# A change to a kernel

A Trainium2 kernel in raw Bass. Each change is traced through the code before it is run; then its result is given, and at the end why.

## The inputs

The reference program's inputs, by name, type and shape:

~~~text
x: float32 [2048, 256]
adj: float32 [2048, 2048]
L0_gnn_weight: float32 [256, 256]
L0_gnn_bias: float32 [256]
L0_gnn_node_w: float32 [256, 1]
L0_gnn_edge_w: float32 [256, 256]
L1_gnn_W_sa: float32 [256, 256]
L1_gnn_a_sa: float32 [1, 512]
L1_gnn_W_gcnb: float32 [256, 256]
L1_gnn_b_gcnb: float32 [256]
L1_gnn_Wa: float32 [1, 512]
L1_gnn_ba: float32 [1]
L1_gnn_Wb: float32 [1, 512]
L1_gnn_bb: float32 [1]
L2_gnn_weight: float32 [256, 256]
L3_gnn_W1: float32 [256, 512]
L3_gnn_b1: float32 [512]
L3_gnn_W2: float32 [512, 512]
L3_gnn_b2: float32 [512]
L3_gnn_W3: float32 [512, 256]
L3_gnn_b3: float32 [256]
~~~

## The kernel

This version passes the check below. Parts that the changes do not touch are left out, as marked.

~~~python
from contextlib import ExitStack
import numpy as np
import concourse.bass as bass
from concourse import mybir
F32 = mybir.dt.float32
F32R = mybir.dt.float32r
BF16 = mybir.dt.bfloat16
F16 = mybir.dt.float16
ALU = mybir.AluOpType
ACT = mybir.ActivationFunctionType
AX_X = mybir.AxisListType.X
RMAX = bass.bass_isa.ReduceOp.max
RADD = bass.bass_isa.ReduceOp.add
HI, LO = 0, 1
class Chain:
    def __init__(self, eng, sem):
        self.eng, self.sem, self.base, self.n = eng, sem, 0, 0
    def link(self, ins):
        ins.then_inc(self.sem, 1)
        self.n += 1
        self.eng.wait_ge(self.sem, self.base + self.n)
    def enter(self, i, per_round):
        self.start, self.per_round = self.base + self.n, per_round
        self.base, self.n = i * per_round + self.start, 0
    def leave(self, rounds):
        assert self.n == self.per_round, (self.n, self.per_round)
        self.base, self.n = self.start + rounds * self.per_round, 0
def wait_from(eng, sem, value):
    if not isinstance(value, int) or value > 0:
        eng.wait_ge(sem, value)
def pause(eng, turns):
    eng.sem_inc(turns, 1)
def tile(tensor, t):
    return tensor[:, bass.ds(t, 1), :].rearrange("p a d -> p (a d)")
def build(nc, x_in, adj_in, w0_in, b0_in, node_in, edge_in, wsa_in, asa_in, wg_in, bg_in,
          wa_in, ba_in, wb_in, bb_in, wl2_in, W1_in, b1_in, W2_in, b2_in, W3_in, b3_in, out):
    N, D = x_in.shape
    HID = W1_in.shape[1]
    P = 128
    T = N // P
    KD = D // P
    KH = HID // P
    CB = 512
    B = N // CB
    TB = CB // P
    HALF = N // 2
    BIG = 2.0 ** 53
    FAR = 1.0e38
    EPS = 1e-5
    SLOPE = 0.01
    XS = 2048.0
    TOP = 16384.0
    RE = 6
    DEEP = RE // 2
    AB = 4
    PAIRS = T // 2
    G_BANK = (6, 7, 4, 5)
    AGG_TILES = (4, 3, 3, 2, 2, 2)
    AHEAD = 3
    STORED = T - TB
    ORDER = [t for k in range(TB) for t in (STORED + k, 3 * k, 3 * k + 1, 3 * k + 2)]
    ROW_BANK = (2, 3, 0, 1)
    P0 = [(what, b, f) for what, b in (("turn", 0), ("turn", 1), ("h", 0), ("turn", 2), ("h", 1), ("turn", 3), ("h", 2),
                                       ("h", 3)) for f in range(KD)]
    P0_SUP = len(P0)
    P0_GROUPS = P0_SUP + T
    TURNS, GROUP, KEPT = T // 2, 4 * KD * P, 3
    LATER_LOADED = {9: 4}
    PLACES = 75
    SUMMED = {t: t - 2 if t < TB - 1 else t - 3 for t in range(2, T) if t != TB - 1}
    HIGH_ROUND = {T - 4: range(0, 2), T - 3: range(2, 6), T - 2: range(6, 10)}
    LOW_ROUND = {T - 2: range(0, 4), T - 1: range(4, 9)}
    TURN_BANK = (4, 5, 6, 6, 6, 7, 6, 6)
    AGG_EARLY = 8
    AGG_FIRST = (2, 2, 1, 1, 1, 1)
    assert HID == CB and N == 2 * 8 * P
    def kept_banks(t):
        return range(max(TB, t + 1) // TB, B) if t < T - 1 else ()
    def banks_kept(t, last):
        return sum(len(kept_banks(r)) for r in range(t)) + sum(c <= last for c in kept_banks(t))
    def kept_places():
        until, first_at = [0] * PLACES, {}
        for r in range(T - 1):
            for c in kept_banks(r):
                tiles = range(max(TB * c, r + 1), TB * c + TB)
                at = next(s for s in range(PLACES) if len(until[s:s + len(tiles)]) == len(tiles)
                          and all(last <= r for last in until[s:s + len(tiles)]))
                until[at:at + len(tiles)] = tiles
                first_at[r, c] = at
        return first_at
    KEPT_FIRST = kept_places()
    assert [KEPT_FIRST[0, c] for c in range(1, B)] == [TB * c - TB for c in range(1, B)]
    def kept_at(t, c):
        return KEPT_FIRST[t, c // TB] + c - max(c // TB * TB, t + 1)
    def w_tiles(w):
        return w.rearrange("(k p) n -> p k n", p=P)
    def vec_row(v):
        return v.rearrange("(a n) -> a n", a=1).to_broadcast([P, v.shape[0]])
    ctx = ExitStack()
    with ctx:
        def sb(stack, name, shape, dt=F32):
            return stack.enter_context(nc.sbuf_tensor(name, shape, dt))
        def pair(stack, name, shape, dt=F32R):
            return [sb(stack, name + n, shape, dt) for n in ("_hi", "_lo")]
        def sem(name):
            return ctx.enter_context(nc.semaphore(name))
        before = ExitStack()
# ... lines 108 to 111 left out
        before = ExitStack()
# ... lines 113 to 118 left out
        before = ExitStack()
        adjb = sb(before, "adjb", [P, AB, N], BF16)
        before.close()
        x16 = sb(ctx, "x16", [P, 2, T, D], F16)
        ident = sb(ctx, "ident", [P, P])
        identb = sb(ctx, "identb", [P, P], F16)
# ... lines 125 to 143 left out
        ROOM_B = KD * (2 * D + 6)
        adjf = sb(ctx, "adjf", [P, ROOM_B + KD * (D + 4) + 2 * D])
        room = adjf[:, :]
        def in_room(first, *shape):
            flat = room[:, first:first + int(np.prod(shape))]
            return flat.rearrange("p (a b) -> p a b", a=shape[0]) if len(shape) == 2 else flat
# ... lines 150 to 155 left out
        ROW_AT = {t: t % 2 if t >= 2 * TB else 0 for t in range(TB, T)}
        def rows_at(k, last):
            return sum(ROW_AT[t] == k for t in range(TB, last + 1))
# ... lines 159 to 178 left out
        Z = sb(lay0, "Z", [P, T])
# ... lines 180 to 189 left out
        def PT(part, t):
            return turned_2[:, part, :, :] if t % 3 == 2 else turned[:, t % 3 * 2 + part, :, :]
# ... lines 192 to 197 left out
        H = pair(lay1, "H", [P, T, D + 2])
# ... lines 199 to 223 left out
        F = sb(w3, "F", [P, T, D])
# ... lines 225 to 229 left out
        G = sb(lay23, "G", [P, T + AHEAD, HID])
        lay23.close()
        lay123.close()
        ps = ctx.enter_context(nc.psum_tensor("ps", [P, 8, CB], F32))
        def bank(n, cols=CB):
            return ps[:, n, 0:cols]
        def agg_bank(layer, b, f):
            return 4 + f + (2 * (b % 2) if layer else 0)
        def bank16(n):
            return ps[:, n, :].bitcast(F16)
        def turned16(t, part, k):
            q = (t % 2 * 2 + part) * KD + k
            return xT16[:, t // 2 % KEPT, q * P:(q + 1) * P]
        def adj(b, jt):
            return adjT[:, bass.ds(b, 1), jt, :].rearrange("p a c -> p (a c)")
        def g16(t, part, c0=0, cols=HID):
            slot = t if t < STORED else t + AHEAD
            return G[:, slot, :].bitcast(F16)[:, part * HID + c0:part * HID + c0 + cols]
        f16 = x16[:, :, :, :].rearrange("p a t d -> p (a t d)").rearrange("p (t c) -> p t c", t=T)
        x_first, x_landed = sem("x_first"), [sem(f"x_landed{c}") for c in range(B)]
        we_landed, we_ready = sem("we_landed"), sem("we_ready")
# ... lines 251 to 265 left out
        p_hi, p_lo, sup_hi, sup_lo = sem("p_hi"), sem("p_lo"), sem("sup_hi"), sem("sup_lo")
        PT_landed = [sem(f"PT_landed{part}") for part in (HI, LO)]
        pv_mm, pv_read, xb_ready = sem("pv_mm"), sem("pv_read"), sem("xb_ready")
        y_normed = sem("y_normed")
# ... lines 270 to 274 left out
        conv_hi, conv_lo = sem("conv_hi"), sem("conv_lo")
# ... lines 276 to 293 left out
        CREDITS = {"act": ((h_f, 2), (r_copied, 2), (relu_ready, TB)), "dve": ((h_lo, 2), (r_maxed, 2), (y2_ready, 2))}
# ... lines 295 to 297 left out
        def _(sp):
# ... lines 299 to 316 left out
            def turn_adj(t):
                sp.wait_ge(adj_landed[t], 16)
                sp.dma_start_transpose(adjT[:, 0, :, t * P:(t + 1) * P], adjb[:, t, :]).then_inc(adjT_landed[t], 16)
            def turn_later(t):
                k = ROW_AT[t]
                sp.wait_ge(row_landed[k], 16 * rows_at(k, t))
                sp.dma_start_transpose(adjT[:, t // TB, :, t % TB * P:(t % TB + 1) * P], rowb[k]) \
                    .then_inc(row_turned[k], 16)
            def turn_p(t, part):
                sp.wait_ge((p_hi, p_lo)[part], 2 * t + 2)
                wait_from(sp, pv_mm, t - 2)
                sp.dma_start_transpose(PT(part, t), (ph, pl)[part][:, :]).then_inc(PT_landed[part], 16)
# ... lines 329 to 354 left out
            with sp.Fori(0, T // 2) as i:
                for u in range(2):
                    sp.wait_ge(y_normed, 3 * T + 2 * i + u + 1)
                    sp.dma_start(out[bass.ds((2 * i + u) * P, P), :], ob[:, u, :]).then_inc(o_stored[u], 16)
            for u in range(2):
                sp.wait_ge(o_stored[u], 16 * (T // 2))
        @block.gpsimd
        def _(pool):
# ... lines 363 to 371 left out
            def norm_factor(m, u):
                pool.wait_ge(var_ready, m + 1)
                own.link(nc.gpsimd.tensor_tensor(rstd[:, u, 0:1], mv[:, u, 1:2], epsc[:, :], ALU.add))
                nc.gpsimd.tensor_tensor(rstd[:, u, 1:2], rstd[:, u, 0:1], mhalf[:, 0:1], ALU.pow) \
                    .then_inc(rstd_ready, 1)
            def bias_x(t, u, used):
                wait_from(pool, used, t - 1)
                nc.gpsimd.tensor_tensor(xb[:, u, :], tile(x, t), brow[:, :], ALU.add).then_inc(xb_ready, 1)
            def load_adj(t):
                if t >= AB:
                    if t < AB + TB:
                        pool.wait_ge(adjT_landed[t % AB], 16)
                    pool.wait_ge(fill_ready, t - AB + 1)
                nc.gpsimd.dma_start(adjb[:, t % AB, :], adj_in[t * P:(t + 1) * P, :]).then_inc(adj_landed[t % AB], 16)
# ... lines 386 to 401 left out
            def load_later(t):
                k = ROW_AT[t]
                if t == TB:
                    pool.wait_ge(w16_ready, 1)
                elif rows_at(k, t) == 1:
                    pool.wait_ge(p1_mm, TURNS)
                    pool.wait_ge(w_ready, 2)
                else:
                    pool.wait_ge(row_turned[k], 16 * (rows_at(k, t) - 1))
                nc.gpsimd.dma_start(rowb[k], adj_in[t * P:(t + 1) * P, :]).then_inc(row_landed[k], 16)
            def conv_high(t):
                pool.wait_ge(y_normed, t + 1)
                nc.gpsimd.tensor_scalar(x16[:, HI, t, :], x[:, t, :], XS, None, ALU.mult).then_inc(conv_hi, 1)
            for t in range(T):
                norm_factor(t, t % 2)
# ... lines 417 to 426 left out
            def own_tile(b, k):
                return adjT[:, b, b * TB + k, k * P:(k + 1) * P]
            def add_diagonal(b):
                pool.wait_ge(tm_ready, 2 * PAIRS * (b + 1))
                pool.wait_ge(agg_mm, KD * (b + 1))
                for k in range(TB):
                    nc.gpsimd.tensor_tensor(own_tile(b, k), own_tile(b, k), identb[:, :], ALU.add).then_inc(diag_added, 1)
            def take_diagonal(b):
                pool.wait_ge(agg_mm, KD * (B + b + 1))
                for k in range(TB):
                    nc.gpsimd.tensor_tensor(own_tile(b, k), own_tile(b, k), identb[:, :], ALU.subtract) \
                        .then_inc(diag_gone, 1)
# ... lines 439 to 482 left out
        def _(pe):
            mm = nc.tensor.matmul
            def project(to, s, cols, w, width, tiles=None):
                tiles = tiles or range(KD)
                for k in tiles:
                    for a, b in ((HI, HI), (HI, LO), (LO, HI)):
                        ins = mm(to, s[a][:, k, cols], w[b][:, k, 0:width],
                                 start=(k == 0 and (a, b) == (HI, HI)),
                                 stop=(k == tiles[-1] and a == LO))
                return ins
# ... lines 493 to 537 left out
            def weighted(t):
                u = t % 2
                wait_from(pe, pv_read, t - 1)
                for part in (HI, LO):
                    pe.wait_ge(PT_landed[part], 16 * (t + 1))
                for jt in range(T):
                    if t == 0 and jt % TB == 0:
                        pe.wait_ge(sup_lo, jt // TB + 1)
                    for part, c0 in ((HI, 0), (HI, D), (LO, 0)):
                        ins = mm(bank(6 + u, D), PT(part, t)[:, jt, :], sup[:, jt, c0:c0 + D],
                                 start=(jt == 0 and (part, c0) == (HI, 0)), stop=(jt == T - 1 and part == LO))
                ins.then_inc(pv_mm, 1)
# ... lines 550 to 563 left out
            def turn16(g):
                to = TURN_BANK[g]
                pe.wait_ge(conv_lo, 2 * g + 2)
                if g == 0:
                    pe.wait_ge(w16_ready, 1)
                if g == 2:
                    pe.wait_ge(pv_read, T - 1)
                if g == 5:
                    pe.wait_ge(pv_read, T)
                if to in TURN_BANK[:g]:
                    pe.wait_ge(t16_read, max(n for n in range(g) if TURN_BANK[n] == to) + 1)
                for i in range(2):
                    for part in (HI, LO):
                        for k in range(KD):
                            q = (2 * i + part) * KD + k
                            ins = nc.tensor.transpose(bank16(to)[:, q * P:(q + 1) * P],
                                                      x16[:, part, 2 * g + i, k * P:(k + 1) * P], identb[:, :])
                ins.then_inc(t16_mm, 1)
            def project16(g):
                if g == 0:
                    pe.wait_ge(w16_ready, 1)
                    pe.wait_ge(e_read, 2 * T)
                if g >= 2:
                    pe.wait_ge(p1_hi, 2 * g - 2)
                    pe.wait_ge(p1_lo, 2 * g - 2)
                    pe.wait_ge(ex_made, g - 1)
                pe.wait_ge(t16_read, g + 1)
                for t in (2 * g, 2 * g + 1):
                    for k in range(KD):
                        for p, q in ((HI, HI), (HI, LO), (LO, HI)):
                            ins = mm(bank(t % 4, D + 4), turned16(t, p, k), w16[:, q, k, :],
                                     start=(k == 0 and (p, q) == (HI, HI)), stop=(k == KD - 1 and p == LO))
                ins.then_inc(p1_mm, 1)
            def left_row(b):
                pe.wait_ge(ex_made, 2 * b + 2)
                if b == 0:
                    pe.wait_ge(t16_read, 6)
                if b == 2:
                    pe.wait_ge(t16_read, TURNS)
                if b % 2:
                    pe.wait_ge(sl_read, (b + 1) // 2)
                for k in range(TB):
                    ins = nc.tensor.transpose(ps[:, 6 if b == 2 else 7, k * P:(k + 1) * P],
                                              ex[:, b * TB + k, 1:2].to_broadcast([P, P]), ident[:, :])
                ins.then_inc(sl_mm, 1)
            def aggregate_tiles(layer, b, f, jts):
                for jt in jts:
# ... lines 611 to 615 left out
                            wait_from(pe, agg_lo, (n - 1 if n <= B else n - 2) * KD + f + 1)
                    if f == 0 and isinstance(b, int) and b == 0:
                        pe.wait_ge(conv_lo, layer * T + jt + 1)
                    for part in (HI, LO):
                        ins = mm(bank(agg_bank(layer, b, f)), x16[:, part, jt, f * P:(f + 1) * P],
                                 adj(b, jt), start=(jt == 0 and part == HI),
                                 stop=(jt == T - 1 and part == LO))
                    if jt == T - 1:
                        ins.then_inc(agg_mm, 1)
            def aggregate(layer, b, f):
                aggregate_tiles(layer, b, f, range(T))
            def agg_early(*jts):
                for jt in jts:
                    if jt == 0:
                        pe.wait_ge(t16_read, 2)
                        for k in range(AB):
                            pe.wait_ge(adjT_landed[k], 16)
                    for f in range(KD):
                        aggregate_tiles(0, 0, f, (jt,))
            weighted(T - 3)
            turn16(0)
            turn16(1)
            weighted(T - 2)
            project16(0)
            weighted(T - 1)
            for g in range(1, TURNS - 1):
                turn16(g + 1)
                project16(g)
                agg_early(g - 1)
                if g == 4:
                    left_row(0)
            project16(TURNS - 1)
            agg_early(TURNS - 2, TURNS - 1)
            left_row(1)
            def attend(b, pair):
                pe.wait_ge(es_lo, b * PAIRS + pair + 1)
                for jt in (2 * pair, 2 * pair + 1):
                    for k in range(TB):
                        if jt == 0 and b:
                            pe.wait_ge(z_ready, (b - 1) * TB + k + 1)
                        for p, q in ((HI, HI), (HI, LO), (LO, HI)):
                            ins = mm(bank(k, D + 2), es[p][:, (b * T + jt) % RE, k * P:(k + 1) * P], H[q][:, jt, :],
                                     start=(jt == 0 and (p, q) == (HI, HI)), stop=(jt == T - 1 and p == LO))
                ins.then_inc(e_used, 1)
            def neighbours(b):
                pe.wait_ge(agg_lo, (b + 1) * KD)
                for k in range(TB):
                    project(bank(G_BANK[k], D + 2), agg, slice(k * P, (k + 1) * P), wgs, D + 2).then_inc(g_mm, 1)
            def block1(b):
                first, tiles = (0, AGG_TILES) if b else (AGG_EARLY, AGG_FIRST)
                wait_from(pe, g_ev, b * TB)
                if b:
# ... lines 668 to 688 left out
            def out2(b):
                pe.wait_ge(w_ready, 3)
                for k in range(TB):
                    if k == 0:
                        pe.wait_ge(agg_lo, (B + b + 1) * KD)
                    pe.wait_ge(relu_ready, TB + (b - 1) * TB + k + 1)
                    project(bank(k, D), agg, slice(k * P, (k + 1) * P), wls, D).then_inc(o2_mm, 1)
# ... lines 696 to 706 left out
            def hidden1(b):
                pe.wait_ge(agg_lo, (2 * B + b + 1) * KD)
                for o in range(KH):
                    pe.wait_ge(h_f, 2 + b * KH + o - 1)
                    for k in range(KD):
                        for p, q in ((HI, HI), (HI, LO), (LO, HI)):
                            ins = mm(bank(o % 2), W1s[p][:, k, o * P:(o + 1) * P], agg[q][:, k, :],
                                     start=(k == 0 and (p, q) == (HI, HI)), stop=(k == KD - 1 and p == LO))
                    ins.then_inc(h_mm, 1)
# ... lines 716 to 745 left out
            def hidden2(b, o):
                pe.wait_ge(h_f, 2 + (B + b - 1) * KH + o + 1)
                for jt in range(T):
                    for part in (HI, LO):
                        ins = mm(bank(4 + o), g16(jt, part, o * P, P), adj(b, jt),
                                 start=(jt == 0 and part == HI), stop=(jt == T - 1 and part == LO))
                ins.then_inc(h_mm, 1)
# ... lines 753 to 776 left out
            def out3(b, k):
                if not isinstance(b, int):
                    pe.wait_ge(o3_read, TB * b + k - TB + 1)
                for jt in range(T):
                    for part in (HI, LO):
                        ins = mm(bank(k, D), adjT[:, bass.ds(b, 1), jt, k * P:(k + 1) * P].rearrange("p a c -> p (a c)"),
                                 f16[:, jt, part * D:part * D + D], start=(jt == 0 and part == HI),
                                 stop=(jt == T - 1 and part == LO))
                ins.then_inc(o3_mm, 1)
# ... lines 786 to 791 left out
        def _(act):
# ... lines 793 to 796 left out
            def group0(n):
                act.wait_ge(p0_mm, n + 1)
                if n < P0_SUP:
                    what, b, f = P0[n]
                    to = (xT0 if what == "turn" else hT)[HI][:, f, b * CB:(b + 1) * CB]
                    run(to, bank(4 + n % 4), ACT.Copy).then_inc(p0_hi, 1)
                else:
                    run(supf[:, n - P0_SUP, :], bank(4 + n % 4, D), ACT.Copy).then_inc(p0_hi, 1)
            def make_fill(t):
                act.wait_ge(adj_landed[t % AB], 16 * (t // AB + 1))
                if t >= 2:
                    act.wait_ge(e_read, 2 * (t - 1))
                run(fill[:, t % 2, :], adjb[:, t % AB, :], ACT.Copy, scale=BIG, bias=-BIG,
                    accum_out=deg[:, t:t + 1]).then_inc(fill_ready, 1)
            def keep_row(t):
                for c in kept_banks(t):
                    first = max(TB * c, t + 1)
                    act.wait_ge(e_mm, B * t + c + 1)
                    at = kept_at(t, first)
                    to = kept[:, at:at + TB * c + TB - first, :].rearrange("p a b -> p (a b)")
                    run(to if t else em[:, 1, c * CB:c * CB + CB], ps[:, c, (first - TB * c) * P:CB], ACT.Copy) \
                        .then_inc(s_kept, 1)
            def place_row0():
                act.wait_ge(s_kept, banks_kept(1, -1))
                act.wait_ge(p0_mm, P0_GROUPS)
                run(kept[:, 0:T - TB, :].rearrange("p a b -> p (a b)"), em[:, 1, CB:N], ACT.Copy).then_inc(row0_placed, 1)
            def exp_row(t):
                act.wait_ge(e_maxed, t + 1)
                run(em[:, t % 2, :], em[:, t % 2, :], ACT.Exp, bias=negm[:, t:t + 1], accum_out=Z[:, t:t + 1]) \
                    .then_inc(exp_done, 1)
            def p_high(t):
                wait_from(act, PT_landed[HI], 16 * t)
                act.wait_ge(exp_done, t + 1)
                for h in range(2):
                    cols = slice(h * HALF, (h + 1) * HALF)
                    if t:
                        act.wait_ge(p_lo, 2 * t - 1 + h)
                    run(ph[:, cols], em[:, t % 2, cols], ACT.Copy, scale=TOP).then_inc(p_hi, 1)
            for n in range(P0_SUP):
                group0(n)
# ... lines 837 to 851 left out
            act.wait_ge(scale_ready, 1)
            for c in range(TB):
                part0 = slice(c * T // TB, (c + 1) * T // TB)
                run(sup[:, part0, 0:D], supf[:, part0, :], ACT.Copy, scale=g1[:, 2:3]).then_inc(sup_hi, 1)
            def conv_high(tiles):
                for t in tiles:
                    if t == 0:
                        act.wait_ge(fill_ready, T - 2)
                    act.wait_ge(y_normed, t + 1)
                    run(x16[:, HI, t, :], x[:, t, :], ACT.Copy, scale=XS).then_inc(conv_hi, 1)
            make_fill(2)
            keep_row(2)
            exp_row(1)
            p_high(1)
            for t in range(2, T):
                if t > TB - 1:
                    keep_row(t)
                if t + 1 < T:
                    make_fill(t + 1)
                if t + 1 == TB - 1:
                    keep_row(t + 1)
                exp_row(t)
                p_high(t)
                conv_high(HIGH_ROUND.get(t, ()))
            conv_high(range(10, 13))
            def turned_read(g):
                act.wait_ge(t16_mm, g + 1)
                act.wait_ge(e_read, 2 * T)
                if g >= KEPT:
                    act.wait_ge(p1_mm, g - KEPT + 1)
                run(xT16[:, g % KEPT, :], bank16(TURN_BANK[g]), ACT.Copy).then_inc(t16_read, 1)
            def projected(g):
                act.wait_ge(p1_mm, g + 1)
                two, at = slice(2 * g, 2 * g + 2), 2 * (g % 2)
                own.link(run(vj[:, two, :], ps[:, at:at + 2, D:D + 1], ACT.Exp, scale=gw[:, 4:5]))
                for i in range(2):
                    t = 2 * g + i
                    run(H[HI][:, t, 0:D], bank(at + i, D), ACT.Copy, scale=vj[:, t, :]).then_inc(p1_hi, 1)
            def column(first, last):
                run(H[HI][:, first:last, D:D + 1], vj[:, first:last, :], ACT.Copy).then_inc(H_ready, 1)
            def left_row(b):
                act.wait_ge(sl_mm, b + 1)
                run(slrow[:, b * CB:(b + 1) * CB], bank(6 if b == 2 else 7), ACT.Copy).then_inc(sl_read, 1)
            def agg_high(layer, b, f):
                act.wait_ge(agg_mm, (layer * B + b) * KD + f + 1)
                run(agg[HI][:, f, :], bank(agg_bank(layer, b, f)), ACT.Copy, scale=1.0 / XS).then_inc(agg_hi, 1)
            def edge_exp(b, pair):
                n, s = b * PAIRS + pair, slice(2 * (b * PAIRS + pair) % RE, 2 * (b * PAIRS + pair) % RE + 2)
                act.wait_ge(tm_ready, 2 * (n + 1))
                wait_from(act, e_used, n + 1 - DEEP)
                own.link(run(es[HI][:, s, :], tm[:, s, :], ACT.Exp, scale=SLOPE - 1.0))
                run(tm[:, s, :], tm[:, s, :], ACT.Exp, scale=SLOPE - 1.0).then_inc(ef_ready, 1)
            def gates(b):
                act.wait_ge(g_ev, (b + 1) * TB)
                run(gate[:, :, :], gate[:, :, :], ACT.Tanh, scale=0.5).then_inc(gate_tanh, 1)
            def gated(b):
                act.wait_ge(gate_ready, b + 1)
                for k in range(TB):
                    run(g4[:, k, :], g4[:, k, :], ACT.Copy, scale=gate[:, k, 1:2]).then_inc(gated_ready, 1)
            def sigmoid(b, k):
                m = b * TB + k
                act.wait_ge(z_ready, m + 1)
                own.link(run(z[:, k, :], z[:, k, :], ACT.Tanh, scale=0.5))
                act.wait_ge(y_normed, T + m - 1)
                run(y[:, k % 2, :], z[:, k, :], ACT.Copy, scale=0.5, bias=0.5).then_inc(sig_ready, 1)
            def conv_high(layer, t, scale):
                act.wait_ge(y_normed, layer * T + t + 1)
                run(x16[:, HI, t, :], x[:, t, :], ACT.Copy, scale=scale).then_inc(conv_hi, 1)
            def block1(b):
                for pair in range(DEEP, PAIRS):
                    if b and pair - DEEP < TB:
                        sigmoid(b - 1, pair - DEEP)
                    edge_exp(b, pair)
                    if pair == 6:
                        for f in range(KD):
                            agg_high(0, b, f)
                        if b == B - 1:
                            act.wait_ge(dsc_ready, 1)
                            for t in range(2 * TB):
                                conv_high(1, t, dsc[:, t:t + 1])
                gates(b)
                if b < B - 1:
                    edge_exp(b + 1, 0)
                gated(b)
                if b < B - 1:
                    edge_exp(b + 1, 1)
                    edge_exp(b + 1, 2)
            turned_read(0)
            turned_read(1)
            projected(0)
            for g in range(1, TURNS - 1):
                turned_read(g + 1)
                projected(g)
                if g == 4:
                    left_row(0)
            edge_exp(0, 0)
            projected(TURNS - 1)
            column(0, T)
            left_row(1)
            edge_exp(0, 1)
            left_row(2)
            left_row(3)
            act.wait_ge(ex_ready, 1)
            run(wi[:, :], ex[:, :, 1], ACT.Exp, scale=SLOPE).then_inc(w_exp, 1)
            edge_exp(0, 2)
            for b in range(B):
                block1(b)
            for t in range(2 * TB, T - TB):
                conv_high(1, t, dsc[:, t:t + 1])
            sigmoid(B - 1, 0)
            sigmoid(B - 1, 1)
            sigmoid(B - 1, 2)
            conv_high(1, T - 4, dsc[:, T - 4:T - 3])
            sigmoid(B - 1, 3)
            for t in range(T - 3, T):
                conv_high(1, t, dsc[:, t:t + 1])
            act.drain().then_inc(l1_done, 1)
            def relu2(b, tiles=range(TB)):
                for k in tiles:
                    n = b * TB + k
                    act.wait_ge(o2_mm, n + 1)
                    act.wait_ge(y2_ready, 2 + n - 1)
                    run(xb[:, k % 2, :], bank(k, D), ACT.Relu, scale=dinv[:, bass.ds(n, 1)]).then_inc(relu_ready, 1)
            agg_high(1, 0, 0)
            for b in range(1, B):
# ... lines 977 to 981 left out
            for k in range(TB):
                relu2(B - 1, (k,))
                for t in range(3 * k, 3 * k + 3):
                    conv_high(2, t, XS)
            for t in range(T - TB, T):
                conv_high(2, t, XS)
            act.wait_ge(wh_landed, 80)
            for f, s in ((W1f[:, :, :], W1s), (W2f, W2s)):
                run(s[HI][:, :, :], f, ACT.Copy).then_inc(wp_hi, 1)
            act.drain().then_inc(l2_done, 1)
            act.wait_ge(l2_done, 4)
            act.wait_ge(wh_landed, 80)
            def hidden(b, o, frm, bias, scale):
                n = b * KH + o
                act.wait_ge(h_mm, n + 1)
                run(hh[HI][:, o, :], bank(frm), ACT.Relu, bias=bias[:, o:o + 1], scale=scale)
                act.wait_ge(r_maxed, 2 + n - 1)
                run(hf[:, o % 2, :], bank(frm), ACT.Relu, bias=bias[:, o:o + 1], scale=scale).then_inc(h_f, 1)
            def rows(b, to, first, width, tiles=range(TB)):
                for k in tiles:
                    act.wait_ge(r_mm, b * TB + k + 1)
                    run(tile(to, b * TB + k + first), bank(2 + k % 2, width), ACT.Copy).then_inc(r_copied, 1)
            def mid(b):
                for o in range(KH):
                    hidden(b, o, o % 2, b1c, 1.0)
                rows(b, G, AHEAD, HID, range(TB - (b == B - 2)))
# ... lines 1008 to 1017 left out
            for jt in ORDER:
# ... lines 1019 to 1021 left out
                else:
                    if jt >= AHEAD:
                        act.wait_ge(c3_lo, ORDER.index(jt - AHEAD) + 1)
                    frm = G[:, jt + AHEAD, :]
                run(g16(jt, HI), frm, ACT.Copy, scale=g1[:, 2:3]).then_inc(c3_hi, 1)
            act.drain().then_inc(h1_done, 1)
            act.wait_ge(h1_done, 4)
# ... lines 1029 to 1035 left out
            for jt in ORDER:
# ... lines 1037 to 1039 left out
                else:
                    frm = F[:, jt, :]
                run(f16[:, jt, 0:D], frm, ACT.Copy, scale=g1[:, 2:3]).then_inc(c3_hi, 1)
            act.drain().then_inc(h2_done, 1)
        @block.vector
        def _(dve):
# ... lines 1046 to 1049 left out
            def split(full, parts):
                own.link(nc.vector.tensor_copy(parts[HI][:, :, :], full))
                own.link(tt(parts[LO][:, :, :], full, parts[HI][:, :, :].bitcast(F32), ALU.subtract))
            def low(to, frm, high):
                return tt(to, frm, high.bitcast(F32), ALU.subtract)
            def normed(m, u, to):
                dve.wait_ge(rstd_ready, m + 1)
                ts(to, y[:, u, :], mv[:, u, 0:1], rstd[:, u, 1:2], ALU.subtract, ALU.mult).then_inc(y_normed, 1)
            def y_free(m):
                dve.wait_ge(y_normed, m - 1)
            def moments(u):
                own.link(nc.vector.bn_stats(stats[:, u, :], y[:, u, :]))
                pause(dve, turns)
                nc.vector.bn_aggr(mv[:, u, :], stats[:, u, :]).then_inc(var_ready, 1)
# ... lines 1064 to 1075 left out
            def scale_of(n):
                dve.wait_ge(gmax_ready, n)
                own.link(ts(g1[:, 3:4], g1[:, 1:2], 1e-30, 1.0 / TOP, ALU.max, ALU.mult))
                nc.vector.reciprocal(g1[:, 2:3], g1[:, 3:4]).then_inc(scale_ready, 1)
            def masked_max(t, u, h):
                dve.wait_ge(e_mm, B * t + 2 * h + 2)
                wait_from(dve, s_kept, banks_kept(t, 2 * h + 1))
                pause(dve, turns)
                banks = ps[:, 2 * h:2 * h + 2, :].rearrange("p a b -> p (a b)")
                cols = slice(h * HALF, (h + 1) * HALF)
                nc.vector.tensor_tensor_reduce(out=em[:, u, cols], in0=banks, in1=fill[:, t % 2, cols], scale=1.0,
                                               scalar=-3.0e38, op0=ALU.add, op1=ALU.max,
                                               accum_out=mx[:, u, h:h + 1]).then_inc(e_read, 1)
            def p_low(t, u):
                wait_from(dve, PT_landed[LO], 16 * t)
                for h in range(2):
                    dve.wait_ge(p_hi, 2 * t + h + 1)
                    cols = slice(h * HALF, (h + 1) * HALF)
                    stt(pl[:, cols], em[:, u, cols], TOP, ph[:, cols], ALU.mult, ALU.subtract).then_inc(p_lo, 1)
            def final0(t, u):
                dve.wait_ge(exp_done, t + 1)
                own.link(ts(rowf[:, u, 0:1], negm[:, t:t + 1], BIG / 2, nl[:, t:t + 1], ALU.is_lt, ALU.mult))
                own.link(nc.vector.reciprocal(rowf[:, u, 1:2], Z[:, t:t + 1]))
                own.link(tt(rowf[:, u, 2:3], rowf[:, u, 0:1], rowf[:, u, 1:2], ALU.mult))
                dve.wait_ge(pv_mm, t + 1)
                dve.wait_ge(xb_ready, t + 1)
                stt(y[:, u, :], bank(6 + u, D), rowf[:, u, 2:3], xb[:, u, :], ALU.mult, ALU.add).then_inc(pv_read, 1)
                dve.wait_ge(pv_read, t + 1)
                moments(u)
            def maxima(t, u):
                dve.wait_ge(fill_ready, t + 1)
                if t == 1:
                    dve.wait_ge(row0_placed, 1)
                masked_max(t, u, 0)
                masked_max(t, u, 1)
                dve.wait_ge(e_read, 2 * t + 2)
                ts(negm[:, t:t + 1], mx[:, u, 0:1], mx[:, u, 1:2], -1.0, ALU.max, ALU.mult).then_inc(e_maxed, 1)
            def weight_products():
                dve.wait_ge(wt1_landed, 7 * 16)
                for k in range(KD):
                    for g, c in ((0, D), (1, 0)):
                        own.link(nc.vector.tensor_tensor_reduce(
                            out=scr, in0=wsx[:, k, 0:D], in1=arow[:, c:c + D], scale=1.0, scalar=0.0,
                            op0=ALU.mult, op1=ALU.add, accum_out=wsx[:, k, D + g:D + g + 1]))
                nc.vector.tensor_reduce(gw[:, 0:1], wsx.rearrange("p a b -> p (a b)"), AX_X, ALU.max,
                                        apply_absolute_value=True).then_inc(wsmax_ready, 1)
            def weight_parts():
                dve.wait_ge(wsmax_all, 1)
                own.link(nc.vector.reduce_max(gw[:, 1:2], bank(4, P), AX_X))
                own.link(ts(gw[:, 3:4], gw[:, 1:2], 1e-30, 1.0 / TOP, ALU.max, ALU.mult))
                own.link(nc.vector.reciprocal(gw[:, 2:3], gw[:, 3:4]))
                own.link(ts(gw[:, 3:4], gw[:, 3:4], 1.0 / XS, None, ALU.mult))
                own.link(ts(gw[:, 4:5], gw[:, 3:4], -SLOPE, None, ALU.mult))
                own.link(ts(w16[:, HI, :, :], wsx, gw[:, 2:3], None, ALU.mult))
                stt(w16[:, LO, :, :], wsx, gw[:, 2:3], w16[:, HI, :, :], ALU.mult, ALU.subtract) \
                    .then_inc(w16_ready, 1)
            def conv_first(tiles):
                for t in tiles:
                    if t == 0:
                        dve.wait_ge(fill_ready, T)
                    dve.wait_ge(conv_hi, t + 1)
                    stt(x16[:, LO, t, :], x[:, t, :], XS, x16[:, HI, t, :], ALU.mult, ALU.subtract) \
                        .then_inc(conv_lo, 1)
            def projected(g):
                two, at = slice(2 * g, 2 * g + 2), 2 * (g % 2)
                dve.wait_ge(p1_hi, 2 * g + 2)
                ts(ex[:, two, :], ps[:, at:at + 2, D:D + 4], gw[:, 3:4], None, ALU.mult).then_inc(ex_made, 1)
                for i in range(2):
                    t = 2 * g + i
                    stt(H[LO][:, t, 0:D], bank(at + i, D), vj[:, t, :], H[HI][:, t, 0:D].bitcast(F32),
                        ALU.mult, ALU.subtract).then_inc(p1_lo, 1)
            def round0(t):
                maxima(t, t % 2)
                if t - 1 in SUMMED:
                    m = SUMMED[t - 1]
                    normed(m, m % 2, x[:, m, :])
                p_low(t - 1, (t - 1) % 2)
                conv_first(LOW_ROUND.get(t, ()))
                if t in SUMMED:
                    final0(SUMMED[t], SUMMED[t] % 2)
            maxima(0, 0)
            for t in range(T):
                n = P0_SUP + t
                dve.wait_ge(p0_hi, n + 1)
                own.link(nc.vector.tensor_copy(nl[:, t:t + 1], ps[:, 4 + n % 4, D:D + 1]))
                nc.vector.tensor_reduce(smax[:, t:t + 1], bank(4 + n % 4, D), AX_X, ALU.max,
                                        apply_absolute_value=True).then_inc(p0_lo, 1)
            nc.vector.reduce_max(nst[:, 0:1], nl[:, :], AX_X).then_inc(node_max, 1)
            dve.wait_ge(p0_lo, P0_GROUPS)
            nc.vector.reduce_max(g1[:, 0:1], smax[:, :], AX_X).then_inc(tmax_ready, 1)
            p_low(0, 0)
            maxima(1, 1)
            dve.wait_ge(node_gmax, 1)
            ts(nst[:, 2:3], nst[:, 1:2], -1.0, None, ALU.mult).then_inc(node_neg, 1)
            scale_of(1)
            for c in range(TB):
                part0 = slice(c * T // TB, (c + 1) * T // TB)
                dve.wait_ge(sup_hi, c + 1)
                stt(sup[:, part0, D:2 * D], supf[:, part0, :], g1[:, 2:3], sup[:, part0, 0:D], ALU.mult, ALU.subtract) \
                    .then_inc(sup_lo, 1)
            dve.wait_ge(node_sum, 1)
            own.link(nc.vector.reciprocal(nst[:, 3:4], nst[:, 4:5]))
            own.link(ts(nst[:, 3:4], nst[:, 3:4], g1[:, 3:4], 1.0 / TOP, ALU.mult, ALU.mult))
            own.link(ts(nl[:, :], nl[:, :], nst[:, 3:4], None, ALU.mult))
            for t in range(2, T):
                round0(t)
                if t == 4:
                    weight_products()
                if t == 7:
                    weight_parts()
            conv_first(range(9, 12))
            p_low(T - 1, 1)
            normed(T - 4, 0, x[:, T - 4, :])
            final0(T - 3, 1)
            conv_first(range(12, 13))
            normed(T - 3, 1, x[:, T - 3, :])
            for part in (HI, LO):
                own.link(nc.vector.memset(H[part][:, :, D + 1:D + 2].bitcast(F32), 0.0))
            final0(T - 2, 0)
            conv_first(range(13, 14))
            projected(0)
            normed(T - 2, 0, x[:, T - 2, :])
            conv_first(range(T - 2, T - 1))
            final0(T - 1, 1)
            projected(1)
            normed(T - 1, 1, x[:, T - 1, :])
            projected(2)
            conv_first(range(T - 1, T))
            for g in range(3, 6):
                projected(g)
            def gate_parts():
                split(wgx, wgs)
                dve.sem_inc(w_ready, 1)
                dve.wait_ge(bias1_landed, 48)
                own.link(tt(ex[:, :, 2:4], ex[:, :, 2:4], bab[:, :, :].to_broadcast([P, T, 2]), ALU.add))
                dve.sem_inc(ex_ready, 1)
                dve.wait_ge(dinv_ready, 1)
                ts(dsc[:, :], dinv[:, :], XS, None, ALU.mult).then_inc(dsc_ready, 1)
                dve.wait_ge(w_exp, 1)
                own.link(ts(wi[:, :], wi[:, :], EPS, None, ALU.mult))
            def agg_low(layer, b, f):
                dve.wait_ge(agg_hi, (layer * B + b) * KD + f + 1)
                stt(agg[LO][:, f, :], bank(agg_bank(layer, b, f)), 1.0 / XS, agg[HI][:, f, :].bitcast(F32),
                    ALU.mult, ALU.subtract).then_inc(agg_lo, 1)
            def edge_scores(b, pair):
                j0 = 2 * pair
                if b and pair == 0:
                    for k in range(2):
                        dve.wait_ge(row_turned[k], 16 * rows_at(k, b * TB + TB - 1))
                own.link(ts(nb[:, :, :], adjT[:, bass.ds(b, 1), j0:j0 + 2, :].rearrange("p a j c -> p (a j) c"), -1.0, -FAR, ALU.add, ALU.mult))
                wait_from(dve, es_lo, b * PAIRS + pair + 1 - DEEP)
                for jt in (j0, j0 + 1):
                    stt(tm[:, (b * T + jt) % RE, :], slrow[:, b * CB:(b + 1) * CB], ex[:, jt, 0:1], nb[:, jt % 2, :],
                        ALU.add, ALU.max).then_inc(tm_ready, 1)
                dve.wait_ge(tm_ready, 2 * (b * PAIRS + pair + 1))
            def edge_low(b, pair):
                n, s = b * PAIRS + pair, slice(2 * (b * PAIRS + pair) % RE, 2 * (b * PAIRS + pair) % RE + 2)
                dve.wait_ge(ef_ready, n + 1)
                wait_from(dve, e_used, n + 1 - DEEP)
                low(es[LO][:, s, :], tm[:, s, :], es[HI][:, s, :]).then_inc(es_lo, 1)
            def neighbours(b):
                for k in range(TB):
                    n = b * TB + k
                    dve.wait_ge(g_mm, n + 1)
                    wait_from(dve, sig_ready, n + 1 - TB)
                    own.link(tt(g4[:, k, :], bank(G_BANK[k], D), brow[:, :], ALU.add))
                    tt(gate[:, k, :], ps[:, G_BANK[k], D:D + 2], tile(ex, n)[:, 2:4], ALU.add).then_inc(g_ev, 1)
            def make_gates(b):
                dve.wait_ge(gate_tanh, b + 1)
                ts(gate[:, :, :], gate[:, :, :], 0.5, 0.5, ALU.mult, ALU.add).then_inc(gate_ready, 1)
# ... lines 1246 to 1258 left out
            def residual(b, k):
                n = b * TB + k
                dve.wait_ge(sig_ready, n + 1)
                own.link(tt(y[:, k % 2, :], y[:, k % 2, :], tile(x, n), ALU.add))
                moments(k % 2)
                if k:
                    normed(T + n - 1, (k - 1) % 2, tile(x, n - 1))
                if k == TB - 1:
                    normed(T + n, k % 2, tile(x, n))
            def block1(b):
                last = b == B - 1
# ... lines 1270 to 1288 left out
                if not last:
                    edge_scores(b + 1, 1)
                    edge_low(b + 1, 1)
                    edge_scores(b + 1, 2)
            def conv_low(layer, t, scale):
                dve.wait_ge(conv_hi, layer * T + t + 1)
                stt(x16[:, LO, t, :], x[:, t, :], scale, x16[:, HI, t, :], ALU.mult, ALU.subtract) \
                    .then_inc(conv_lo, 1)
            for k in range(AB):
# ... lines 1298 to 1300 left out
            edge_scores(0, 0)
            projected(TURNS - 2)
            edge_scores(0, 1)
            projected(TURNS - 1)
            dve.wait_ge(H_ready, 1)
            low(H[LO][:, :, D:D + 1], vj[:, :, :], H[HI][:, :, D:D + 1]).then_inc(H_ready, 1)
# ... lines 1307 to 1327 left out
            def block2(b, between=lambda k: None):
                for k in range(TB):
                    n = b * TB + k
                    dve.wait_ge(relu_ready, TB + n + 1)
                    if k >= 2:
                        normed(2 * T + n - 2, k % 2, tile(x, n - 2))
                    y_free(2 * T + n)
                    tt(y[:, k % 2, :], xb[:, k % 2, :], tile(x, n), ALU.add).then_inc(y2_ready, 1)
# ... lines 1336 to 1338 left out
                for k in (TB - 2, TB - 1):
                    normed(2 * T + b * TB + k, k % 2, tile(x, b * TB + k))
            agg_low(1, 0, 0)
            for b in range(1, B):
# ... lines 1343 to 1345 left out
            agg_low(1, B - 1, 1)
            block2(B - 1, lambda k: [conv_low(2, t, XS) for t in range(3 * k, 3 * k + 3)])
            for t in range(T - TB, T):
                conv_low(2, t, XS)
            for n, (f, s) in enumerate(((W1f[:, :, :], W1s), (W2f, W2s))):
                dve.wait_ge(wp_hi, n + 1)
# ... lines 1352 to 1354 left out
            def weight_bound(i, w):
                nc.vector.tensor_reduce(wm[:, i, 0:1], w.rearrange("p a b -> p (a b)"), AX_X, ALU.max,
                                        apply_absolute_value=True).then_inc(wmax_ready, 1)
            def hidden_low(b, first=0):
                for o in range(KH):
                    n = b * KH + o
                    dve.wait_ge(h_f, 2 + n + 1)
                    low(hh[LO][:, o, :], hf[:, o % 2, :], hh[HI][:, o, :]).then_inc(h_lo, 1)
                    nc.vector.reduce_max(gm[:, bass.ds(n - first, 1)], hf[:, o % 2, :], AX_X).then_inc(r_maxed, 1)
            def bound_scale(n):
                dve.wait_ge(wmax_all, n - 1)
                own.link(ts(wm[:, n - 2, 1:2], wm[:, n - 2, 1:2], HID / TOP, None, ALU.mult))
                dve.wait_ge(r_maxed, 2 + (n - 1) * T)
                nc.vector.reduce_max(g1[:, 0:1], gm[:, :], AX_X).then_inc(tmax_ready, 1)
                dve.wait_ge(gmax_ready, n)
                own.link(ts(g1[:, 3:4], g1[:, 1:2], wm[:, n - 2, 1:2], 1e-30, ALU.mult, ALU.max))
                nc.vector.reciprocal(g1[:, 2:3], g1[:, 3:4]).then_inc(scale_ready, 1)
# ... lines 1372 to 1396 left out
            def final3(t, u):
                at = 4 + t if t < TB else t % TB
                y_free(3 * T + t)
                dve.wait_ge(o3_mm, t + 1)
                dve.wait_ge(xb_ready, T + t + 1)
                stt(y[:, u, :], bank(at, D), g1[:, 3:4], xb[:, u, :], ALU.mult, ALU.add).then_inc(o3_read, 1)
                dve.wait_ge(o3_read, t + 1)
                moments(u)
            def store3(t, u, stored):
                wait_from(dve, o_stored[u], 16 * stored)
                normed(3 * T + t, u, ob[:, u, :])
# ... lines 1408 to 1410 left out
            def pair3(i):
                final3(2 * i, 0)
                store3(2 * i - 1, 1, i - 1)
                final3(2 * i + 1, 1)
                store3(2 * i, 0, i)
# ... lines 1416 to 1419 left out
_INS = ['x', 'adj', 'L0_gnn_weight', 'L0_gnn_bias', 'L0_gnn_node_w', 'L0_gnn_edge_w', 'L1_gnn_W_sa', 'L1_gnn_a_sa',
        'L1_gnn_W_gcnb', 'L1_gnn_b_gcnb', 'L1_gnn_Wa', 'L1_gnn_ba', 'L1_gnn_Wb', 'L1_gnn_bb', 'L2_gnn_weight',
        'L3_gnn_W1', 'L3_gnn_b1', 'L3_gnn_W2', 'L3_gnn_b2', 'L3_gnn_W3', 'L3_gnn_b3']
def kernel(**inputs):
    import concourse.bacc as bacc
    from concourse.bass_utils import run_bass_kernel_spmd
    nc = bacc.Bacc("TRN2", target_bir_lowering=False, num_devices=1)
    arrays, args = {}, []
    for name in _INS:
        a = np.ascontiguousarray(inputs[name])
        arrays[f"in_{name}"] = a
        args.append(nc.dram_tensor(f"in_{name}", a.shape, mybir.dt.from_np(a.dtype), kind="ExternalInput").ap())
    out = nc.dram_tensor("out", inputs["x"].shape, F32, kind="ExternalOutput").ap()
    build(nc, *args, out)
    return run_bass_kernel_spmd(nc, [arrays], core_ids=[0]).results[0]["out"]
~~~

## The check

Each version is built for the chip and then run in the instruction-level simulator with its race detector on. The run must end, and the outputs must be finite and agree with the reference within bounds. A version can fail by a data race, a semaphore race, a deadlock, NaN or inf, wrong values, a read of memory that it has not written, or a refusal by the build. The simulator fills memory that was never written with NaN and refuses most reads of bytes that still belong to an earlier tile.

## Change 1, to the kernel above

~~~diff
--- before.py
+++ after.py
@@ -69,7 +69,6 @@
     PLACES = 75
     SUMMED = {t: t - 2 if t < TB - 1 else t - 3 for t in range(2, T) if t != TB - 1}
     HIGH_ROUND = {T - 4: range(0, 2), T - 3: range(2, 6), T - 2: range(6, 10)}
-    LOW_ROUND = {T - 2: range(0, 4), T - 1: range(4, 9)}
     TURN_BANK = (4, 5, 6, 6, 6, 7, 6, 6)
     AGG_EARLY = 8
     AGG_FIRST = (2, 2, 1, 1, 1, 1)
@@ -637,10 +636,12 @@
             turn16(1)
             weighted(T - 2)
             project16(0)
+            project16(1)
             weighted(T - 1)
             for g in range(1, TURNS - 1):
                 turn16(g + 1)
-                project16(g)
+                if g > 1:
+                    project16(g)
                 agg_early(g - 1)
                 if g == 4:
                     left_row(0)
@@ -873,7 +874,7 @@
                 exp_row(t)
                 p_high(t)
                 conv_high(HIGH_ROUND.get(t, ()))
-            conv_high(range(10, 13))
+            conv_high(range(10, 12))
             def turned_read(g):
                 act.wait_ge(t16_mm, g + 1)
                 act.wait_ge(e_read, 2 * T)
@@ -938,10 +939,14 @@
                     edge_exp(b + 1, 2)
             turned_read(0)
             turned_read(1)
+            act.wait_ge(y_normed, T - 3)
+            run(x16[:, HI, T - 4, :], x[:, T - 4, :], ACT.Copy, scale=XS).then_inc(conv_hi, 1)
             projected(0)
+            projected(1)
             for g in range(1, TURNS - 1):
                 turned_read(g + 1)
-                projected(g)
+                if g > 1:
+                    projected(g)
                 if g == 4:
                     left_row(0)
             edge_exp(0, 0)
@@ -1150,7 +1155,6 @@
                     m = SUMMED[t - 1]
                     normed(m, m % 2, x[:, m, :])
                 p_low(t - 1, (t - 1) % 2)
-                conv_first(LOW_ROUND.get(t, ()))
                 if t in SUMMED:
                     final0(SUMMED[t], SUMMED[t] % 2)
             maxima(0, 0)
@@ -1177,29 +1181,39 @@
             own.link(nc.vector.reciprocal(nst[:, 3:4], nst[:, 4:5]))
             own.link(ts(nst[:, 3:4], nst[:, 3:4], g1[:, 3:4], 1.0 / TOP, ALU.mult, ALU.mult))
             own.link(ts(nl[:, :], nl[:, :], nst[:, 3:4], None, ALU.mult))
-            for t in range(2, T):
+            for t in range(2, T - 2):
                 round0(t)
                 if t == 4:
                     weight_products()
                 if t == 7:
                     weight_parts()
-            conv_first(range(9, 12))
+            maxima(T - 2, 0)
+            normed(T - 6, 0, x[:, T - 6, :])
+            p_low(T - 3, 1)
+            dve.wait_ge(p_lo, 2 * T - 4)
+            maxima(T - 1, 1)
+            final0(T - 5, 1)
+            p_low(T - 2, 0)
+            conv_first(range(0, 4))
+            normed(T - 5, 1, x[:, T - 5, :])
+            final0(T - 4, 0)
+            conv_first(range(4, 7))
             p_low(T - 1, 1)
             normed(T - 4, 0, x[:, T - 4, :])
             final0(T - 3, 1)
-            conv_first(range(12, 13))
+            conv_first(range(7, 13))
             normed(T - 3, 1, x[:, T - 3, :])
             for part in (HI, LO):
                 own.link(nc.vector.memset(H[part][:, :, D + 1:D + 2].bitcast(F32), 0.0))
             final0(T - 2, 0)
+            projected(0)
             conv_first(range(13, 14))
-            projected(0)
             normed(T - 2, 0, x[:, T - 2, :])
+            projected(1)
             conv_first(range(T - 2, T - 1))
             final0(T - 1, 1)
-            projected(1)
+            projected(2)
             normed(T - 1, 1, x[:, T - 1, :])
-            projected(2)
             conv_first(range(T - 1, T))
             for g in range(3, 6):
                 projected(g)
~~~

### Trace

1. The hunks in order. The sizes used are T=16, TB=4, B=4, TURNS=8 and KD=2.
- Constants: `LOW_ROUND` goes.
- PE: `project16(1)` moves ahead of `weighted(15)` (banks 2, 3; `p1_mm`).
- ACT: the tail converts tiles 10 and 11 only. Tile 12 follows `turned_read(1)` (`x16` HI, `conv_hi`), and `projected(1)` moves ahead of `turned_read(2)` (`vj`, `H`, `p1_hi`).
- DVE `round0`: loses its `conv_first` call.
- DVE tail: rounds 14 and 15 are written out, with `maxima(15)` ahead of `final0(11)` and a wait on `p_lo`. The `conv_first` and `projected` calls are regrouped (`em`, `mx`, `y`, `mv`, `pl`, `x16` LO).

2. Is any tile dropped or done twice on DVE?
- `SUMMED` is {2:0, 4:1, 5:2, ..., 13:10, 14:11, 15:12}. Round 13 ends with `final0(10)`, having done `normed(9)` and `p_low(12)`.
- The new tail does `maxima` 14, 15; `p_low` 13, 14, 15; `final0` 11 to 15; `normed` 10 to 15.
- `conv_first` takes 0-3, 4-6, 7-12, 13, 14, 15. `projected` takes 0, 1, 2, then 3-5, with 6 and 7 later as before.
- All are once each and in ascending order, so ordinal waits such as `conv_lo`, `y_normed` and `ex_made` keep their meaning. `LOW_ROUND` has no remaining printed user.

3. Does `maxima(15)` overwrite `em[:,1]` too early?
- The last readers of row 13 are `p_high(13)` on ACT and `p_low(13)` on DVE. `p_low(13)` waits `p_hi` 28, which is all of `p_high(13)`.
- `p_lo` reaches 2*13+2 = 28 at its end, and `dve.wait_ge(p_lo, 2 * T - 4)` waits for 28. The Trainium skill's VectorE page says that the drain between operations does not make same-engine dependences safe and that a semaphore does; this wait supplies it.
- `fill[:,1,:]` needs `fill_ready` 16. `make_fill(15)` waits `e_read` 28, met by row 13, and stands before `exp_row(14)`. `s_kept` for row 15 comes from `keep_row(14)` and earlier, also before it.
- `em[:,0]` for row 14 is rewritten after `final0(10)`, whose wait on its own `pv_read` follows `p_low(12)`. This place closes.

4. Can the move of `final0(11)` behind `maxima(15)` block PE?
- The `scores` calls are left out. The printed tail begins with `weighted(13)`, which waits `pv_read` 12 and so needs `final0(11)`.
- `weighted(12)` needs `pv_read` 11, met in round 13, and PT 12, whose low half came from `p_low(12)`. Neither needs `maxima(15)`.
- If row 15's scores precede the printed tail, as its lack of any later scores call indicates, no cycle forms.
- `final0(11)` needs `pv_mm` 12, which does not depend on row 15 either.

5. Do the P buffers advance?
- ACT: `p_high(14)` waits `p_lo` 27, 28, met by `p_low(13)`, and the landing of P13 HI. `p_low(14)` waits `p_hi` 29, 30. `p_high(15)` waits `p_lo` 29, 30. `p_low(15)` waits `p_hi` 32 and `PT_landed[LO]` 240.
- `turn_p(14)` needs `pv_mm` 12, `turn_p(15)` needs 13. `weighted(12)` gives 13 and waits on none of these.
- `conv_first(0..3)` before them needs `conv_hi` 4, given in ACT rounds 12 and 13. `conv_first(4..6)` needs 7, given in ACT round 14 before `p_high(15)`. No cycle.

6. Does tile 12's delayed high conversion deadlock or miscount?
- `conv_first(7..12)` needs `conv_hi` 13. ACT gives 10 and 11 after `y_normed` 12 (`normed(11)`, already issued), then runs `turned_read(0)` and `turned_read(1)`.
- Those need `t16_mm` 2 and `e_read` 32. `turn16(1)` needs `conv_lo` 4, already given, and stands after `weighted(13)`, whose needs are met. ACT then waits `y_normed` 13, from `normed(12)`, which DVE issues before `conv_first(7..12)`.
- Tiles 13-15 are on Pool by elimination; its calls are left out. A Pool conversion of tile 13 waits `y_normed` 14, given by `normed(13)` after `conv_first(12)`, so it cannot stand in for ACT's thirteenth increment.
- `conv_first(13)` likewise stands before `normed(14)`, and `conv_first(14)` before `normed(15)`. The shared semaphore stays unambiguous.

7. Is `x16` LO safe over `adjb`? `conv_first(0)` still waits `fill_ready` 16, so every fill has read its row. HI still waits `fill_ready` 14, covering the last rows in slots 0 and 1. Closed.

8. Are `y`, `mv` and `rstd` overwritten early?
- `final0(11)` writes slot 1 after `normed(9)`; `final0(12)` writes slot 0 after `normed(10)`; 13 follows 11, 14 follows 12, 15 follows 13. Each has DVE links or waits in between.
- Pool's `norm_factor` waits the matching `var_ready`, which comes after those readers. Closed.

9. What does `project16(1)` before `weighted(15)` touch?
- It writes banks 2 and 3. `project16(0)` has already waited `e_read` 32, so those score banks are free. For g=1 it needs `t16_read` 2, which ACT gives without `weighted(15)`.
- `weighted(15)` writes bank 7 after `pv_read` 14. `project16(2)` reuses banks 0 and 1 after `p1_hi` 2, `p1_lo` 2 and `ex_made` 1; `project16(3)` reuses 2 and 3 after 4, 4 and 2.
- DVE reads banks 2 and 3 only after `p1_hi` 4, so ACT and DVE do not meet there.

10. Does the new `projected` order stop?
- DVE `projected(0)` needs ACT's `projected(0)`, which needs `project16(0)` after `weighted(14)`, which needs `pv_read` 13. All are earlier. `projected(1)` needs `p1_mm` 2 from `project16(1)`, also before `weighted(15)`.
- DVE `projected(2)` before `normed(15)` needs `project16(2)`: `turn16(2)` needs `conv_lo` 6 and `pv_read` 15, `turn16(3)` needs `conv_lo` 8 and `t16_read` 3, and ACT's `turned_read(3)` needs `p1_mm` 1. None needs `y_normed` 16. Closed.

11. Do earlier writes land on live bytes?
- `turned_read(0)` now runs after `y_normed` 12, formerly 13, so `p_low(15)` need not be finished. The place of `xT16` is left out. Its explicit `act.wait_ge(e_read, 2 * T)` remains, and this trace shows no reader beyond that wait.
- `H` rows 2 and 3 may now be written during `weighted(15)` and before `final0(15)`. The unmoved memset of a column in every row of `H` already comes before `final0(14)`, and rows 0 and 1 were already written before `weighted(15)`. That argues against a large live buffer under `H`, though small lay0 tensors such as `Z` cannot be placed from the printed lines.

12. The forecast is a pass: counts match, the waits form no cycle, and the riskiest printed access, `maxima(15)` over `em[:,1]`, is closed by `dve.wait_ge(p_lo, 2 * T - 4)`. The remaining risk is a race from the unseen layout of `xT16` or `H`.

Verdict before the run: it passes the check (chance of passing: 78 in 100).

### Result

The version passed the check. It also gave the right result on a Trainium2 chip.

## Why change 1 passed

A near version failed with a semaphore race:

~~~text
SemaphoreRace: Pool (I-393) increments semaphore 164:conv_hi from 13 to 14 and is not ordered after DVE (I-7718)'s wait for it >= 13, which can be met by Activation (I-6285) (incremented it to 13) and also by this update: on hardware the wait may pass after either.
~~~

From that version to this one:

~~~diff
--- before.py
+++ after.py
@@ -1202,7 +1202,6 @@
             normed(T - 4, 0, x[:, T - 4, :])
             final0(T - 3, 1)
-            conv_first(range(7, 12))
+            conv_first(range(7, 13))
             normed(T - 3, 1, x[:, T - 3, :])
-            conv_first(range(12, 13))
             for part in (HI, LO):
                 own.link(nc.vector.memset(H[part][:, :, D + 1:D + 2].bitcast(F32), 0.0))
~~~

The place that the near version broke is the shared count `conv_hi`. ACT now converts tile 12 late, after `turned_read(1)`, behind `act.wait_ge(y_normed, T - 3)`. Pool's `conv_high(t)` increments the same semaphore after `pool.wait_ge(y_normed, t + 1)`, which for tile 13 is 14.

DVE's wait for tile 12 is `dve.wait_ge(conv_hi, t + 1)`, value 13. `normed(T - 3, 1, x[:, T - 3, :])` raises `y_normed` to 14 and so releases Pool. In this version `conv_first(range(7, 13))` puts the wait for 13 ahead of that `normed`, so Pool's increment follows the wait.

The near version issued `normed(T - 3, ...)` first and `conv_first(range(12, 13))` after it. Its message names that fault: Pool takes `conv_hi` from 13 to 14, unordered after DVE's wait for 13, which ACT's increment should meet. The instruction is likely Pool's conversion of tile 13; its call is left out. Pool could then supply the thirteenth count before ACT had written tile 12.

The rule, from the message, is that an increment able to meet a wait meant for another must be ordered after that wait, or after the increments that the wait counted. The result adds a correct chip run of this version; no chip run of the near version is shown.

The trace in hindsight. The forecast was right. Step 6 decided it: `normed(13)` comes after the wait for tile 12, so Pool "cannot stand in for ACT's thirteenth increment". Step 12 named `maxima(15)` as riskiest, whereas the near run failed at `conv_hi`.

On step 3, the VectorE page speaks of a read after a write on one engine; `maxima(15)` over `em[:,1]` is a write after a read. The wait on `p_lo` orders it all the same.

Step 5 is false in "`conv_first(0..3)` before them" as far as `p_low(14)` goes: `p_low(T - 2, 0)` is issued before `conv_first(range(0, 4))`.

Step 11 is false in "rows 0 and 1 were already written before `weighted(15)`": `project16(0)` was issued before it, but `weighted(15)` waits for no `p1_hi`, so the writes could overlap it.

Step 4 rested on the left-out `scores` calls, step 6 on Pool's left-out calls, step 11 on an unseen layout. The pass settles those doubts for the simulator run.

To carry over. When a conversion counted on a semaphore shared by several engines is delayed, check that the consumer's wait for its count is issued before the instruction that releases the next engine's increment, or that this increment is ordered after those that the wait counts.
